# A change to a kernel

A Trainium2 kernel in raw Bass. Each change is traced through the code before it is run; then its result is given, and at the end why.

## The inputs

From the reference program:

~~~python
kernel_name = 'mk_xattn_ffn_d1_seqx_r4_ab06d1'
~~~

The reference program's inputs, by name, type and shape:

~~~text
x: float32 [4, 1024, 256]
ctx_1024: float32 [4, 64, 256]
mask_Bx1xSxS2_ik1: int32 [4, 1, 1024, 64]
L0_xattn_Wq: float32 [256, 256]
L0_xattn_bq: float32 [256]
L0_xattn_Wk: float32 [256, 16]
L0_xattn_bk: float32 [16]
L0_xattn_Wv: float32 [256, 16]
L0_xattn_bv: float32 [16]
L0_xattn_Wo: float32 [256, 256]
L0_xattn_bo: float32 [256]
L0_ffn_mix_kernel: float32 [3, 256]
L0_ffn_W1: float32 [9, 256, 64]
L0_ffn_b1: float32 [9, 64]
L0_ffn_W2: float32 [9, 64, 256]
L0_ffn_b2: float32 [9, 256]
L0_ffn_Wo1: float32 [256, 64]
L0_ffn_bo1: float32 [64]
L0_ffn_Wo2: float32 [64, 9]
L0_ffn_bo2: float32 [9]
L0_ffn_gamma: float32 [256]
L0_ffn_beta: float32 [256]
~~~

## The kernel

This version passes the check below. Parts that the changes do not touch are left out, as marked.

~~~python
from contextlib import ExitStack
import numpy as np
import concourse.bass as bass
from concourse import mybir
F32 = mybir.dt.float32
F32R = mybir.dt.float32r
BF16 = mybir.dt.bfloat16
I32 = mybir.dt.int32
ALU = mybir.AluOpType
ACT = mybir.ActivationFunctionType
AX = mybir.AxisListType
P = 128
B, S, D = 4, 1024, 256
SK = 64
H, DK = 16, 16
NPATH, DM = 9, 64
CH = 512
NJ = S // CH
NT = CH // P
KD = D // P
NQ = 4
NPAIR = H // 2
NM = 5
EPS = 1e-5
MASKED = -float(2.0 ** 100)
C_ID = 0
C_D4 = C_ID + P
C_IDK = C_D4 + 4 * SK
C_SEL = C_IDK + 4 * SK
C_E = C_SEL + NQ * 4 * SK
C_BC = C_E + NPAIR * 32
C_VM = C_BC + KD * NT * P
C_IO = C_VM + 32
C_N = C_IO + NPATH
# ... lines 35 to 52 left out
def layer_program(nc, x, ctx, mask, Wq, bq, Wk, bk, Wv, bv, Wo, bo, mixk, W1, b1, W2, b2,
                  Wo1, bo1, Wo2, bo2, gamma, beta, consts, out):
    with ExitStack() as stack:
        def sb(name, shape, dt=F32):
            return stack.enter_context(nc.sbuf_tensor(name, shape, dt))
        def sem(name):
            return stack.enter_context(nc.semaphore(name))
        stack.enter_context(nc.allow_non_contiguous_dma("biases, one value per partition"))
        cst = sb("cst", [P, C_N])
# ... lines 62 to 87 left out
        def ln_buffers(n):
            return (sb(f"st{n}", [P, NT, 2, 3]), sb(f"su{n}", [P, NT, 3]), sb(f"dm{n}", [P, NT]), sb(f"mu{n}", [P, NT]),
                    sb(f"va{n}", [P, NT]), sb(f"vb{n}", [P, NT]), sb(f"ve{n}", [P, NT]), sb(f"rs{n}", [P, NT]))
# ... lines 91 to 130 left out
        ps = stack.enter_context(nc.psum_tensor("ps", [P, 8, CH], F32))
        ident = cst[:, C_ID:C_ID + P]
        ps_b = ps[:, 2, 0:CH // 2].bitcast(BF16)
        s_ident, s_rows, s_cst = sem("identity_loaded"), sem("score_constants_loaded"), sem("other_constants_loaded")
        s_ctx, s_wk, s_wq = sem("context_loaded"), sem("key_value_weights_loaded"), sem("wq_loaded")
        s_wo_in, s_wf = sem("wo_loaded"), sem("ffn_weights_loaded")
        s_x = [sem(f"x_loaded{j}") for j in range(NJ)]
        s_m = [sem(f"mask_loaded{j}") for j in range(NJ)]
# ... lines 139 to 142 left out
        s_setup_pe, s_setup_v = sem("setup_products"), sem("setup_copies")
        s_km = sem("score_operands_built")
        s_ln1s, s_ln1h, s_ln1p = sem("ln1_stats"), sem("ln1_halves"), sem("ln1_var_parts")
        s_ln1v, s_ln1r, s_ln1b, s_ln1 = sem("ln1_var"), sem("ln1_rstd"), sem("ln1_bias"), sem("ln1_done")
        s_ln2s, s_ln2h, s_ln2p = sem("ln2_stats"), sem("ln2_halves"), sem("ln2_var_parts")
        s_ln2v, s_ln2r, s_ln2 = sem("ln2_var"), sem("ln2_rstd"), sem("ln2_done")
        s_ln3s, s_ln3h, s_ln3p = sem("ln3_stats"), sem("ln3_halves"), sem("ln3_var_parts")
        s_ln3v, s_ln3r, s_ln3 = sem("ln3_var"), sem("ln3_rstd"), sem("ln3_done")
        s_mb, s_xb = sem("mask_bias"), sem("x_plus_bo")
        s_mTp, s_mT = sem("maskT_in_psum"), sem("maskT_copied")
        s_mrow = sem("mask_rows_placed")
        s_xTp, s_xTh, s_xTl = sem("xT_in_psum"), sem("xT_hi"), sem("xT_lo")
        s_qp, s_qh, s_ql = sem("q_in_psum"), sem("q_hi"), sem("q_lo")
        s_sn, s_mx = sem("scores_for_max"), sem("max_taken")
        s_nmh, s_nm = sem("negmax_hi"), sem("negmax_split")
        s_nTp, s_nT, s_nrow = sem("negmaxT_in_psum"), sem("negmaxT_copied"), sem("negmax_rows_placed")
        s_st, s_e = sem("scoresT_in_psum"), sem("exp_done")
        s_o, s_dn, s_osb = sem("pv_in_psum"), sem("denominators_in_psum"), sem("pv_copied")
        s_rd, s_bc, s_oT = sem("denominators_inverted"), sem("inverse_spread"), sem("attn_normalised")
        s_wo, s_x1 = sem("wo_in_psum"), sem("x1_done")
        s_x2p, s_x2T = sem("x2T_in_psum"), sem("x2T_copied")
        s_mix1, s_mix2, s_xm = sem("mix_one_term"), sem("mix_two_terms"), sem("mixed")
        s_xmh, s_xml = sem("mixed_hi"), sem("mixed_lo")
        s_f, s_fa, s_fv = sem("ffn_slot_filled"), sem("ffn_slot_read_by_act"), sem("ffn_slot_read_by_dve")
        s_g1, s_g2, s_g3, s_g4, s_oh = sem("gate_scores"), sem("gate_max"), sem("gate_cand"), sem("gate_index"), sem("onehot")
        s_res, s_x1b, s_yg, s_yo = sem("ffn_residual"), sem("x1_plus_beta"), sem("times_gamma"), sem("out_ready")
        s_xh2f, s_sel, s_hh, s_hl = sem("xh2_kept"), sem("path_selected"), sem("selected_hi"), sem("selected_lo")
        s_out = [sem(f"out_stored{j}") for j in range(NJ)]
        def at(b, per_row, n):
            return b * per_row + n
        xr = x.rearrange("b (j k p) d -> p b j k d", p=P, k=NT)
        outr = out.rearrange("b (j k p) d -> p b j k d", p=P, k=NT)
        mr = mask.rearrange("b o (j k p) s -> p (b o) j k s", p=P, k=NT)
        def halves(par):
            return (slice(0, 64), slice(64, 128)) if par == 0 else (slice(64, 128), slice(0, 64))
        def row_broadcast(vec, n, parts=P):
            return vec.rearrange("(o n) -> o n", o=1).broadcast_to([parts, n])
        USES = ["h4", "h0", "h1", "gate", "h2", "h3", "rep0", "rep1", "rep2", "rep3", "rep4", "w2a", "w2b"]
        NU = len(USES)
        BY_ACT = [u in ("h4", "h0", "h1", "h2", "h3") for u in USES]
        NFA, NFV = sum(BY_ACT), NU - sum(BY_ACT)
        def slot(j, u):
            n = j * NU + USES.index(u)
            return n, 6 + n % 2
        def reads_before(n, by_act):
            return sum(BY_ACT[i % NU] == by_act for i in range(n))
        block = stack.enter_context(nc.Block())
        @block.sync
        def _(sp):
            def load(dst, src, s):
                sp.dma_start(dst, src).then_inc(s, 16)
            load(ident, consts[:, C_ID:C_ID + P], s_ident)
            load(xin[:, 0], xr[:, 0, 0], s_x[0])
            load(min_[:, 0], mr[:, 0, 0], s_m[0])
            load(cst[:, C_D4:C_E], consts[:, C_D4:C_E], s_rows)
            def twice(rows):
                return rows.rearrange("p (o t) -> p o t", o=1).broadcast_to([rows.shape[0], 2, CH])
            def place_mask(b, j):
                sp.wait_ge(s_st, at(b, NJ * NPAIR, j * NPAIR))
                sp.wait_ge(s_mT, at(b, NJ, j + 1))
                for par in range(2):
                    _, mrow = halves(par)
                    sp.dma_start(qh[mrow, par::2, :].bitcast(F32), twice(mT[mrow, :])).then_inc(s_mrow, 16)
            def place_maxima(b, j):
                sp.wait_ge(s_nT, at(b, NJ, j + 1))
                for par in range(2):
                    r0 = halves(par)[1].start
                    sp.dma_start(ql[r0:r0 + 32, par::2, :].bitcast(F32), twice(nmT)).then_inc(s_nrow, 16)
            def next_inputs(b, j):
                sp.wait_ge(s_ln1, at(b, NJ, j + 1))
                sp.wait_ge(s_xb, at(b, NJ, j + 1))
                sp.dma_start(xin[:, j], xr[:, b + 1, j]).then_inc(s_x[j], 16)
                sp.wait_ge(s_mb, at(b, NJ, j + 1))
                sp.dma_start(min_[:, j], mr[:, b + 1, j]).then_inc(s_m[j], 16)
            def store(b, j):
                sp.wait_ge(s_yo, 1 + at(b, NJ, j + 1))
                sp.dma_start(outr[:, b, j], y[:, :, :]).then_inc(s_out[j], 16)
            def row(r, feed_forward, more):
                for j in range(NJ):
                    front = (r, 1) if j == 0 else (r + 1, 0)
                    if j == 0 or more:
                        place_mask(*front)
                    if more:
                        next_inputs(r, j)
                    if not feed_forward and j == 0:
                        load_ffn_weights()
                    if j == 0 or more:
                        place_maxima(*front)
                    if feed_forward:
                        store(r - 1, j)
            def load_ffn_weights():
                for c in range(KD):
                    load(w1_32[:, c, 0:NPATH * DM].rearrange("p (n m) -> p n m", n=NPATH),
                         W1[:, c * P:(c + 1) * P, :].rearrange("n p m -> p n m"), s_wf)
                load(w1_32[:, :, NPATH * DM:], Wo1.rearrange("(c p) m -> p c m", p=P), s_wf)
                load(w2_32[:, 0:4, :], W2[0:8].rearrange("(t a) m d -> (a m) t d", a=2), s_wf)
                load(w2_32[0:DM, 4, :], W2[8], s_wf)
                load(w2_32[DM:DM + NPATH, 4, :], b2, s_wf)
                load(wo2[DM:, :], Wo2, s_wf)
                load(b1s[:, 0:4], b1[0:8].rearrange("(t a) m -> (a m) t", a=2), s_wf)
                load(b1s[0:DM, 4:5], b1[8].rearrange("(m o) -> m o", o=1), s_wf)
                load(b1s[DM:, 4:5], bo1.rearrange("(m o) -> m o", o=1), s_wf)
                load(bo2s[:, :], row_broadcast(bo2, NPATH), s_wf)
                load(mks[:, :, :], mixk.rearrange("t (c p) -> p t c", p=P), s_wf)
                load(gms[:, :], row_broadcast(gamma, D), s_wf)
                load(bts[:, :], row_broadcast(beta, D), s_wf)
            place_mask(0, 0)
            load(xin[:, 1], xr[:, 0, 1], s_x[1])
            load(min_[:, 1], mr[:, 0, 1], s_m[1])
            load(cst[:, C_E:], consts[:, C_E:], s_cst)
            load(bos[:, :], row_broadcast(bo, D), s_wo_in)
            load(wo[:, :, :], Wo.rearrange("(c p) n -> p c n", p=P), s_wo_in)
            place_maxima(0, 0)
            row(0, False, True)
            with sp.Fori(1, B - 1) as r:
                row(r, True, True)
            row(B - 1, True, False)
            for j in range(NJ):
                store(B - 1, j)
            for j in range(NJ):
                sp.wait_ge(s_out[j], 16 * B + (16 if j == NJ - 1 else 0))
        @block.tensor
        def _(pe):
            def two_pass(out_, lhs, rhs):
                for i in range(2):
                    for k in range(KD):
                        nc.tensor.matmul(out_, lhs[i](k), rhs(k), start=(i == 0 and k == 0), stop=False)
            def third_pass(out_, lhs, rhs):
                for k in range(KD):
                    mm = nc.tensor.matmul(out_, lhs(k), rhs(k), start=False, stop=(k == KD - 1))
                return mm
            def context_transposed():
                pe.wait_ge(s_ident, 16)
                pe.wait_ge(s_ctx, 16)
                for b in range(B):
                    for k in range(KD):
                        i = (k * B + b) * SK
                        mm = nc.tensor.transpose(ps[:, 3, i:i + SK], ctx_in[:, b, k * P:(k + 1) * P], ident[0:SK, 0:SK])
                mm.then_inc(s_setup_pe, 1)
            def keys_values():
                pe.wait_ge(s_setup_v, 2)
                pe.wait_ge(s_wk, 16 * WK_LOADS)
                for k in range(KD):
                    mm = nc.tensor.matmul(ps[:, 4, 0:B * SK].rearrange("p (b s) -> p b s", b=B), wk8[:, k, :],
                                          ctxT[:, k, :, 0, :], start=(k == 0), stop=(k == KD - 1))
                mm.then_inc(s_setup_pe, 1)
                for b in range(B):
                    for k in range(KD):
                        mm = nc.tensor.matmul(ps[:, 5, b * DK:(b + 1) * DK], ctxT[:, k, b, :, :], wv[:, k, :],
                                              start=(k == 0), stop=(k == KD - 1))
                mm.then_inc(s_setup_pe, 1)
            def t1(b, j, later=True):
                pe.wait_ge(s_mb, at(b, NJ, j + 1))
                pe.wait_ge(s_mx, at(b, NJ * NT, j * NT))
                for k in range(NT):
                    mm = nc.tensor.transpose(ps_b[:, k * P:(k + 1) * P], mb[:, k, :, :], ident_b[:, :])
                mm.then_inc(s_mTp, 1)
                pe.wait_ge(s_ln1, at(b, NJ, j + 1))
                pe.wait_ge(s_nT, at(b, NJ, j))
                for c in range(KD):
                    if later:
                        pe.wait_ge(s_x2T, at(b, NJ * KD, (j - 2) * KD + c + 1))
                    for k in range(NT):
                        mm = nc.tensor.transpose(ps[:, c, k * P:(k + 1) * P], xh1[:, k, c * P:(c + 1) * P], ident)
                    mm.then_inc(s_xTp, 1)
            def wq(b, j):
                pe.wait_ge(s_xTl, at(b, NJ, j + 1))
                for m in range(KD):
                    ms = slice(m * P, (m + 1) * P)
                    two_pass(ps[:, m, :], (lambda k: wqh[:, k, ms], lambda k: wql[:, k, ms]), lambda k: xTh[:, k, :])
                    third_pass(ps[:, m, :], lambda k: wqh[:, k, ms], lambda k: xTl[:, k, :]).then_inc(s_qp, 1)
            def scores_for_max(b, j, k):
                if k == 0:
                    pe.wait_ge(s_qh, at(b, NJ, j + 1))
                    pe.wait_ge(s_mrow, at(b, 32 * NJ, 32 * (j + 1)))
                    pe.wait_ge(s_km, at(b, 3, 3))
                    pe.wait_ge(s_mT, at(b, NJ, j + 1))
                    pe.wait_ge(s_rd, at(b, NJ, j))
                if k == 1:
                    pe.wait_ge(s_oT, at(b, NJ, j))
                if k >= 2:
                    pe.wait_ge(s_mx, at(b, NJ * NT, j * NT + k - 1))
                for q in range(NQ):
                    bank = 2 + 2 * (k % 2) + q // 2
                    mm = nc.tensor.matmul(ps[:, bank, (q % 2) * 256:(q % 2 + 1) * 256],
                                          qh[:, q, k * P:(k + 1) * P], kmh[:, q % 2, :],
                                          start=True, stop=True)
                mm.then_inc(s_sn, 1)
            def negmax_transposed(b, j):
                pe.wait_ge(s_nm, at(b, NJ, j + 1))
                pe.wait_ge(s_ql, at(b, NJ, j + 1))
                pe.wait_ge(s_x1, at(b, 2 * NJ, 2 * j))
                for k in range(NT):
                    mm = nc.tensor.transpose(ps[0:32, 0, k * P:(k + 1) * P], nm[:, k, :].bitcast(F32), ident)
                mm.then_inc(s_nTp, 1)
            def scores_transposed(b, j, front):
                if front:
                    pe.wait_ge(s_mT, at(b, NJ, j + 2))
                pe.wait_ge(s_nrow, at(b, 32 * NJ, 32 * (j + 1)))
                pe.wait_ge(s_mx, at(b, NJ * NT, (j + 1) * NT))
                for p in range(NPAIR):
                    q, c = p // 2, slice((p % 2) * P, (p % 2 + 1) * P)
                    bank = 2 + p % 4
                    if p >= 4 and p % 2 == 0:
                        pe.wait_ge(s_e, at(b, NJ * 4, j * 4 + p // 2 - 1))
                    nc.tensor.matmul(ps[:, bank, :], kmh[:, q % 2, c], qh[:, q, :], start=True, stop=False)
                    nc.tensor.matmul(ps[:, bank, :], kml[:, q % 2, c], qh[:, q, :], start=False, stop=False)
                    nc.tensor.matmul(ps[:, bank, :], kms[:, q, c], ql[:, q, :],
                                     start=False, stop=True).then_inc(s_st, 1)
            def pv(b, j, front, f):
                o = 0 if f else 6
                if not f:
                    pass
                elif front:
                    pe.wait_ge(s_ql, at(b, NJ, j + 2))
                else:
                    pe.wait_ge(s_x2T, at(b, NJ * KD, j * KD))
                for half in range(2):
                    pe.wait_ge(s_e, at(b, NJ * 4, j * 4 + 2 * half + 2))
                    for p in range(4):
                        mm = nc.tensor.matmul(ps[32 * p:32 * p + 32, o + half, :], vd[:, :], e[:, 4 * half + p, :],
                                              start=True, stop=True)
                mm.then_inc(s_o, 1)
                for p in range(NPAIR):
                    for k in range(NT):
                        mm = nc.tensor.matmul(ps[32 * k:32 * k + 32, 2, 0:P], cst[:, C_E + 32 * p:C_E + 32 * p + 32],
                                              e[:, p, k * P:(k + 1) * P], start=(p == 0), stop=(p == NPAIR - 1))
                mm.then_inc(s_dn, 1)
            def spread(b, j):
                pe.wait_ge(s_rd, at(b, NJ, j + 1))
                for c in range(KD):
                    for k in range(NT):
                        w = C_BC + (c * NT + k) * P
                        mm = nc.tensor.matmul(ps[:, 4 + c, k * P:(k + 1) * P], cst[:, w:w + P], rD[:, :],
                                              start=True, stop=True)
                mm.then_inc(s_bc, 1)
            def project_out(b, j, tiles, front):
                if tiles[0] == 0:
                    if front:
                        pe.wait_ge(s_ql, at(b, NJ, j + 2))
                    pe.wait_ge(s_osb, at(b, NJ, j + 1))
                    pe.wait_ge(s_oT, at(b, NJ, j + 1))
                for k in tiles:
                    for c in range(KD):
                        mm = nc.tensor.matmul(ps[:, k // 2, (k % 2) * D:(k % 2 + 1) * D], osb[:, c, k * P:(k + 1) * P],
                                              wo[:, c, :], start=(c == 0), stop=(c == KD - 1))
                mm.then_inc(s_wo, 1)
            def t2(b, j, front):
                if front:
                    pe.wait_ge(s_nT, at(b, NJ, j + 2))
                pe.wait_ge(s_ln2, at(b, NJ, j + 1))
                for c in range(KD):
                    for k in range(NT):
                        mm = nc.tensor.transpose(ps[:, c, k * P:(k + 1) * P], xh2[:, j, k, c * P:(c + 1) * P], ident)
                    mm.then_inc(s_x2p, 1)
            def take_slot(b, j, u):
                n, bank = slot(j, u)
                before = n - 2
                by_act = BY_ACT[before % NU]
                if by_act:
                    pe.wait_ge(s_fa, at(b, NJ * NFA, reads_before(before + 1, True)))
                elif before < 0:
                    pe.wait_ge(s_fv, 1 + at(b, NJ * NFV, 0))
                else:
                    pe.wait_ge(s_fv, 1 + at(b, NJ * NFV, reads_before(before + 1, False)))
                return ps[:, bank, :]
            def w1(b, j, m):
                o = take_slot(b, j, f"h{m}")
                js, ms = slice(j * CH, (j + 1) * CH), slice(m * P, (m + 1) * P)
                pe.wait_ge(s_xmh, at(b, NJ * KD, (j + 1) * KD))
                two_pass(o, (lambda k: w1h[:, k, ms], lambda k: w1l[:, k, ms]), lambda k: xmh[:, k, js])
                pe.wait_ge(s_xml, at(b, NJ * KD, (j + 1) * KD))
                third_pass(o, lambda k: w1h[:, k, ms], lambda k: xml[:, k, js]).then_inc(s_f, 1)
            def gate(b, j):
                o = take_slot(b, j, "gate")
                pe.wait_ge(s_fa, at(b, NJ * NFA, j * NFA + 1))
                for k in range(NT):
                    mm = nc.tensor.matmul(o[:, k * NPATH:(k + 1) * NPATH], thT[DM:, k * P:(k + 1) * P],
                                          wo2[DM:, :], start=True, stop=True)
                mm.then_inc(s_f, 1)
            def rep(b, j, m):
                o = take_slot(b, j, f"rep{m}")
                if m == 0:
                    pe.wait_ge(s_oh, at(b, NJ, j + 1))
                for k in range(NT):
                    ks = slice(k * P, (k + 1) * P)
                    for a in range(2):
                        p = 2 * m + a
                        if p < NPATH:
                            sel = oh[:, k, p:p + 1].broadcast_to([P, DM])
                            mm = nc.tensor.matmul(o[a * DM:(a + 1) * DM, ks], sel, ident_b[:, :], start=True, stop=True)
                        else:
                            mm = nc.tensor.matmul(o[DM:DM + NPATH, ks], oh[:, k, 0:NPATH], ident_b[:, :],
                                                  start=True, stop=True)
                mm.then_inc(s_f, 1)
            def w2_product(b, j, i):
                o = take_slot(b, j, ("w2a", "w2b")[i])
                for k in (2 * i, 2 * i + 1):
                    ks, n = slice(k * P, (k + 1) * P), 0
                    for h, w in ((hmh, w2h), (hmh, w2l), (hml, w2h)):
                        for m in range(NM):
                            if n < NM and k == 0:
                                pe.wait_ge(s_hh, at(b, NJ * NM, j * NM + m + 1))
                            if h is hml and k == 0:
                                pe.wait_ge(s_hl, 1 + at(b, NJ * NM, j * NM + m + 1))
                            r = P if m < 4 else DM + NPATH
                            n += 1
                            mm = nc.tensor.matmul(o[:, (k % 2) * D:(k % 2 + 1) * D], h[0:r, m, ks], w[0:r, m, :],
                                                  start=(n == 1), stop=(n == 3 * NM))
                mm.then_inc(s_f, 1)
            def step(n, front, f, after):
                if n:
                    scores_transposed(*n, front)
                if front:
                    wq(*front)
                if f:
                    w1(*f, 4)
                    w1(*f, 0)
                    w1(*f, 1)
                    gate(*f)
                if n:
                    pv(*n, front, f)
                if f:
                    w1(*f, 2)
                    w1(*f, 3)
                    rep(*f, 0)
                if n:
                    spread(*n)
                if f:
                    rep(*f, 1)
                if front:
                    scores_for_max(*front, 0)
                if f:
                    rep(*f, 2)
                if front:
                    scores_for_max(*front, 1)
                if f:
                    rep(*f, 3)
                if front:
                    scores_for_max(*front, 2)
                if n:
                    project_out(*n, (0, 1), front)
                if f:
                    rep(*f, 4)
                if front:
                    scores_for_max(*front, 3)
                if n:
                    project_out(*n, (2, 3), front)
                if f:
                    w2_product(*f, 0)
                if front:
                    negmax_transposed(*front)
                if f:
                    w2_product(*f, 1)
                if n:
                    t2(*n, front)
                if after:
                    t1(*after, bool(n))
            context_transposed()
            pe.wait_ge(s_id, 1)
            t1(0, 0, False)
            keys_values()
            pe.wait_ge(s_wqh, 1)
            pe.wait_ge(s_wql, 1)
            pe.wait_ge(s_setup_v, 5)
            pe.wait_ge(s_cst, 16)
            pe.wait_ge(s_wo_in, 32)
            step(None, (0, 0), None, (0, 1))
            step((0, 0), (0, 1), None, (1, 0))
            step((0, 1), (1, 0), None, (1, 1))
            for done in (s_w1h, s_w1l, s_w2h, s_w2l):
                pe.wait_ge(done, 1)
            with pe.Fori(1, B - 1) as r:
                step((r, 0), (r, 1), (r - 1, 0), (r + 1, 0))
                step((r, 1), (r + 1, 0), (r - 1, 1), (r + 1, 1))
            step((B - 1, 0), (B - 1, 1), (B - 2, 0), None)
            step((B - 1, 1), None, (B - 2, 1), None)
            step(None, None, (B - 1, 0), None)
            step(None, None, (B - 1, 1), None)
        @block.scalar
        def _(act):
            def load(dst, src, s):
                act.dma_start(dst, src).then_inc(s, 16)
            load(ctx_in, ctx.rearrange("b s d -> s b d"), s_ctx)
            load(wk[:, :, :], Wk.rearrange("(c p) n -> p c n", p=P), s_wk)
            load(wv[:, :, :], Wv.rearrange("(c p) n -> p c n", p=P), s_wk)
            load(bks[:, :], bk.rearrange("(h p o) -> h p o", h=1, o=1).broadcast_to([P // DK, DK, 1]), s_wk)
            load(bvs[:, :], row_broadcast(bv, DK), s_wk)
            load(wq32, Wq.rearrange("(c p) n -> p c n", p=P), s_wq)
            load(bqs[:, :], bq.rearrange("(c p) -> p c", p=P), s_wq)
            def wq_high():
                act.wait_ge(s_wq, 32)
                nc.scalar.activation(wqh[:, :, :], wq32, ACT.Copy).then_inc(s_wqh, 1)
            def split_ffn_weights():
                act.wait_ge(s_wf, 16 * WF_LOADS)
                nc.scalar.activation(w1h[:, :, :], w1_32, ACT.Copy).then_inc(s_w1h, 1)
                nc.scalar.activation(w2h[:, 0:4, :], w2_32[:, 0:4, :], ACT.Copy)
                r = DM + NPATH
                nc.scalar.activation(w2h[0:r, 4, :], w2_32[0:r, 4, :], ACT.Copy).then_inc(s_w2h, 1)
            def copies_t1(b, j):
                act.wait_ge(s_mTp, at(b, NJ, j + 1))
                act.wait_ge(s_mrow, at(b, 32 * NJ, 32 * j))
                nc.scalar.activation(mT[:, :], ps_b, ACT.Copy).then_inc(s_mT, 1)
                act.wait_ge(s_qp, at(b, NJ * KD, j * KD))
                for c in range(KD):
                    act.wait_ge(s_xTp, at(b, NJ * KD, j * KD + c + 1))
                    nc.scalar.activation(xTh[:, c, :], ps[:, c, :], ACT.Copy).then_inc(s_xTh, 1)
            def q_hi(b, j):
                act.wait_ge(s_st, at(b, NJ * NPAIR, j * NPAIR))
                for m in range(KD):
                    act.wait_ge(s_qp, at(b, NJ * KD, j * KD + m + 1))
                    for par in range(2):
                        r, _ = halves(par)
                        a = nc.scalar.activation(qh[r, 2 * m + par, :], ps[r, m, :], ACT.Identity, bias=bqs[r, m:m + 1])
                a.then_inc(s_qh, 1)
            def maxima(b, j):
                act.wait_ge(s_nTp, at(b, NJ, j + 1))
                act.wait_ge(s_nrow, at(b, 32 * NJ, 32 * j))
                nc.scalar.activation(nmT, ps[0:32, 0, :], ACT.Copy).then_inc(s_nT, 1)
            def softmax_exp(b, j):
                act.wait_ge(s_dn, at(b, NJ, j))
                for i in range(4):
                    act.wait_ge(s_st, at(b, NJ * NPAIR, j * NPAIR + 2 * i + 2))
                    bank = 2 + 2 * (i % 2)
                    nc.scalar.activation(e[:, 2 * i:2 * i + 2, :], ps[:, bank:bank + 2, :], ACT.Exp).then_inc(s_e, 1)
            def pv_copy(b, j, f):
                act.wait_ge(s_o, at(b, NJ, j + 1))
                act.wait_ge(s_wo, at(b, 2 * NJ, 2 * j))
                o = 0 if f else 6
                nc.scalar.activation(osb[:, :, :], ps[:, o:o + 2, :], ACT.Copy).then_inc(s_osb, 1)
            def copy_t2(b, j):
                act.wait_ge(s_xm, at(b, NJ * KD, 0))
                for c in range(KD):
                    act.wait_ge(s_x2p, at(b, NJ * KD, j * KD + c + 1))
                    nc.scalar.activation(x2T[:, c, 1 + j * CH:1 + (j + 1) * CH], ps[:, c, :], ACT.Copy).then_inc(s_x2T, 1)
            def layernorm1_apply(b, j):
                act.wait_ge(s_xTp, at(b, NJ * KD, j * KD))
                act.wait_ge(s_ln1b, at(b, NJ, j + 1))
                for k in range(NT):
                    a = nc.scalar.activation(xh1[:, k, :], xin[:, j, k, :], ACT.Identity,
                                             bias=ln1[5][:, k:k + 1], scale=ln1[7][:, k:k + 1])
                a.then_inc(s_ln1, 1)
            def mixed_hi(b, j):
                for c in range(KD):
                    act.wait_ge(s_xm, at(b, NJ * KD, j * KD + c + 1))
                    nc.scalar.activation(xmh[:, c, j * CH:(j + 1) * CH], xm[:, c, :], ACT.Copy).then_inc(s_xmh, 1)
            def hidden(b, j, m):
                n, bank = slot(j, f"h{m}")
                act.wait_ge(s_f, at(b, NJ * NU, n + 1))
                if m == 4:
                    act.wait_ge(s_hl, 1 + at(b, NJ * NM, j * NM))
                    nc.scalar.activation(hs[0:DM, 4, :], ps[0:DM, bank, :], ACT.Identity, bias=b1s[0:DM, 4:5])
                    nc.scalar.activation(thT[DM:, :], ps[DM:, bank, :], ACT.Tanh, bias=b1s[DM:, 4:5]).then_inc(s_fa, 1)
                else:
                    nc.scalar.activation(hs[:, m, :], ps[:, bank, :], ACT.Identity, bias=b1s[:, m:m + 1]).then_inc(s_fa, 1)
            def keep_xh2(b, j):
                act.wait_ge(s_yg, 1 + at(b, NJ, j))
                nc.scalar.activation(xh2f[:, :, :], xh2[:, j], ACT.Copy).then_inc(s_xh2f, 1)
            def selected_hi(b, j, m):
                act.wait_ge(s_fv, 1 + at(b, NJ * NFV, j * NFV + m + 2))
                if m < 4:
                    nc.scalar.activation(hmh[:, m, :], hs[:, m, :], ACT.Copy).then_inc(s_hh, 1)
                else:
                    r = DM + NPATH
                    nc.scalar.activation(hmh[0:r, 4, :], h4s[0:r, :], ACT.Copy).then_inc(s_hh, 1)
            def step(n, front, f, after):
                if n:
                    softmax_exp(*n)
                if f and f[1] == 0 and n:
                    mixed_hi(*f)
                if front:
                    q_hi(*front)
                if f:
                    hidden(*f, 4)
                    hidden(*f, 0)
                    hidden(*f, 1)
                if f and f[1] == 0 and n:
                    mixed_hi(f[0], 1)
                if n:
                    pv_copy(*n, f)
                if f:
                    hidden(*f, 2)
                    hidden(*f, 3)
                    keep_xh2(*f)
                if after:
                    layernorm1_apply(*after)
                if f:
                    for m in range(NM):
                        selected_hi(*f, m)
                if f and f[1] == 0 and not n:
                    mixed_hi(f[0], 1)
                if n and n[1] == 0 and not f:
                    split_ffn_weights()
                if front:
                    maxima(*front)
                if n:
                    copy_t2(*n)
                if n and not front:
                    mixed_hi(n[0], 0)
                if after:
                    copies_t1(*after)
# ... lines 644 to 660 left out
        def _(dve):
            v = nc.vector
            def memsets():
                v.memset(x2T[:, :, 0:1], 0.0).then_inc(s_fv, 1)
                v.memset(x2T[:, :, S + 1:S + 2], 0.0)
                v.memset(oh[:, :, :], 0.0)
            def transposed_context_copied():
                dve.wait_ge(s_wk, 16 * WK_LOADS)
                v.tensor_copy(wk8[:, :, :].rearrange("p c (h d) -> p c h d", h=8),
                              wk[:, :, :].rearrange("p c (h d) -> p c h d", h=1).broadcast_to([P, KD, 8, DK])).then_inc(s_setup_v, 1)
                dve.wait_ge(s_setup_pe, 1)
                for a in range(2):
                    ins = v.tensor_copy(ctxT[:, :, :, a, :], ps[:, 3, :].rearrange("p (c b s) -> p c b s", c=KD, b=B))
                ins.then_inc(s_setup_v, 1)
# ... lines 675 to 686 left out
            def constant_rows():
                dve.wait_ge(s_rows, 16)
                for q in range(NQ):
                    _, m = halves(q % 2)
                    v.tensor_copy(kms[m, q, :], cst[m, C_SEL + q * 256:C_SEL + (q + 1) * 256])
                for par in range(2):
                    _, m = halves(par)
                    a = v.tensor_copy(kmh[m, par, :], cst[m, C_IDK:C_IDK + 256])
                a.then_inc(s_kc, 1)
            def wq_lo():
                dve.wait_ge(s_wqh, 1)
                v.tensor_tensor(wql[:, :, :], wq32, wqh[:, :, :].bitcast(F32), ALU.subtract).then_inc(s_wql, 1)
            def ffn_weights_lo():
                dve.wait_ge(s_w1h, 1)
                v.tensor_tensor(w1l[:, :, :], w1_32, w1h[:, :, :].bitcast(F32), ALU.subtract).then_inc(s_w1l, 1)
                dve.wait_ge(s_w2h, 1)
                v.tensor_tensor(w2l[:, 0:4, :], w2_32[:, 0:4, :], w2h[:, 0:4, :].bitcast(F32), ALU.subtract)
                r = DM + NPATH
                v.tensor_tensor(w2l[0:r, 4, :], w2_32[0:r, 4, :], w2h[0:r, 4, :].bitcast(F32),
                                ALU.subtract).then_inc(s_w2l, 1)
                dve.wait_ge(s_w2l, 1)
                v.memset(hs[DM:, 4, :], 1.0).then_inc(s_ones, 1)
            def finish(b, j):
                c = at(b, NJ, j + 1)
                dve.wait_ge(s_ln3, c)
                dve.wait_ge(s_out[0], 16 * B)
                v.tensor_tensor(y[:, :, :], xh2f[:, :, :], gms[:, :].rearrange("p (k d) -> p k d", k=1).broadcast_to([P, NT, D]),
                                ALU.mult).then_inc(s_yg, 1)
                dve.wait_ge(s_yg, 1 + c)
                dve.wait_ge(s_x1b, c)
                v.tensor_tensor(y[:, :, :], y[:, :, :], x1b[:, :, :], ALU.add).then_inc(s_yo, 1)
            def row_stats(src, ln, tiles):
                for k in tiles:
                    a = v.bn_stats(ln[0][:, k].rearrange("p a c -> p (a c)"), src(k))
                return a
# ... lines 722 to 734 left out
            def stats(src, ln, sems, count, sign=1.0):
                row_stats(src, ln, range(NT)).then_inc(sems[0], 1)
                variance(ln, sems, count, count, sign)
            def normalise(dst, src, ln, s_r, s_done, count):
                dve.wait_ge(s_r, count)
                for k in range(NT):
                    a = v.tensor_scalar(dst(k), src(k), ln[3][:, k:k + 1], ln[7][:, k:k + 1], ALU.subtract, ALU.mult)
                a.then_inc(s_done, 1)
            def layernorm1_stats(b, j):
                c = at(b, NJ, j + 1)
                dve.wait_ge(s_x[j], at(b, 16, 16))
                stats(lambda k: xin[:, j, k, :], ln1, (s_ln1s, s_ln1h, s_ln1p, s_ln1v), c, -1.0)
                dve.wait_ge(s_m[j], at(b, 16, 16))
                dve.wait_ge(s_mTp, at(b, NJ, j))
                v.tensor_scalar(mb[:, :, :, :], min_[:, j].rearrange("p k (a s) -> p k a s", a=1).broadcast_to([P, NT, 2, SK]),
                                0, MASKED, ALU.is_equal, ALU.mult).then_inc(s_mb, 1)
            def x_lo(b, j):
                dve.wait_ge(s_qp, at(b, NJ * KD, j * KD))
                for c in range(KD):
                    dve.wait_ge(s_xTh, at(b, NJ * KD, j * KD + c + 1))
                    a = v.tensor_tensor(xTl[:, c, :], ps[:, c, :], xTh[:, c, :].bitcast(F32), ALU.subtract)
                a.then_inc(s_xTl, 1)
            def q_lo(b, j):
                dve.wait_ge(s_qh, at(b, NJ, j + 1))
                for m in range(KD):
                    for par in range(2):
                        r, _ = halves(par)
                        a = v.scalar_tensor_tensor(out=ql[r, 2 * m + par, :], in0=ps[r, m, :], scalar=bqs[r, m:m + 1],
                                                   in1=qh[r, 2 * m + par, :].bitcast(F32), op0=ALU.add, op1=ALU.subtract)
                a.then_inc(s_ql, 1)
            def take_max(b, j, k):
                dve.wait_ge(s_sn, at(b, NJ * NT, j * NT + k + 1))
                bank = 2 + 2 * (k % 2)
                v.tensor_reduce(mx[:, k, :].rearrange("p (a h) -> p a h", a=2),
                                ps[:, bank:bank + 2, :].rearrange("p a (h s) -> p a h s", s=SK),
                                AX.X, ALU.max).then_inc(s_mx, 1)
            def negate_max(b, j):
                dve.wait_ge(s_mx, at(b, NJ * NT, (j + 1) * NT))
                v.tensor_scalar(nm[:, :, 0:H], mx[:, :, :], -1.0, None, ALU.mult).then_inc(s_nmh, 1)
                dve.wait_ge(s_nmh, at(b, NJ, j + 1))
                v.scalar_tensor_tensor(out=nm[:, :, H:2 * H], in0=mx[:, :, :], scalar=-1.0,
                                       in1=nm[:, :, 0:H].bitcast(F32), op0=ALU.mult, op1=ALU.subtract).then_inc(s_nm, 1)
            def invert(b, j):
                dve.wait_ge(s_dn, at(b, NJ, j + 1))
                v.reciprocal(rD[:, :], ps[:, 2, 0:P]).then_inc(s_rd, 1)
            def attn_normalise(b, j):
                dve.wait_ge(s_bc, at(b, NJ, j + 1))
                dve.wait_ge(s_osb, at(b, NJ, j + 1))
                v.tensor_tensor(osb[:, :, :], osb[:, :, :], ps[:, 4:6, :], ALU.mult).then_inc(s_oT, 1)
            def x1_stats(b, j, half):
                c = at(b, NJ, j + 1)
                h = slice(2 * half, 2 * half + 2)
                dve.wait_ge(s_xb, c)
                dve.wait_ge(s_wo, at(b, 2 * NJ, 2 * j + half + 1))
                v.tensor_tensor(x1[:, j, h, :], ps[:, half, :].rearrange("p (k d) -> p k d", d=D), x1[:, j, h, :],
                                ALU.add).then_inc(s_x1, 1)
                dve.wait_ge(s_x1, at(b, 2 * NJ, 2 * j + half + 1))
                row_stats(lambda k: x1[:, j, k, :], ln2, (2 * half, 2 * half + 1)).then_inc(s_ln2s, 1)
                if half:
                    variance(ln2, (s_ln2s, s_ln2h, s_ln2p, s_ln2v), c, 2 * c)
            def layernorm2_apply(b, j, f):
                c = at(b, NJ, j + 1)
                if f:
                    dve.wait_ge(s_xh2f, at(f[0], NJ, f[1] + 1))
                normalise(lambda k: xh2[:, j, k, :], lambda k: x1[:, j, k, :], ln2, s_ln2r, s_ln2, c)
# ... lines 800 to 814 left out
            def mixed_lo(b, j):
                for c in range(KD):
                    dve.wait_ge(s_xmh, at(b, NJ * KD, j * KD + c + 1))
                    js = slice(j * CH, (j + 1) * CH)
                    v.tensor_tensor(xml[:, c, js], xm[:, c, :], xmh[:, c, js].bitcast(F32), ALU.subtract).then_inc(s_xml, 1)
# ... lines 820 to 830 left out
                def per_tile(t):
                    return t[:, :].rearrange("p (k n) -> p k n", n=1).broadcast_to([P, NT, NPATH])
# ... lines 833 to 839 left out
            def select(b, j, m, n):
                use, bank = slot(j, f"rep{m}")
                dve.wait_ge(s_fa, at(b, NJ * NFA, j * NFA + min(m + 2, NFA)))
                dve.wait_ge(s_f, at(b, NJ * NU, use + 1))
                r = P if m < 4 else DM + NPATH
                dst = hs[:, m, :] if m < 4 else h4s[0:r, :]
                v.tensor_tensor(dst, hs[0:r, m, :], ps[0:r, bank, :], ALU.mult).then_inc(s_fv, 1)
                if not n and m > 2:
                    selected_lo(b, j, m - 3)
            def selected_lo(b, j, m):
                dve.wait_ge(s_hh, at(b, NJ * NM, j * NM + m + 1))
                r = P if m < 4 else DM + NPATH
                src = hs[:, m, :] if m < 4 else h4s[0:r, :]
                v.tensor_tensor(hml[0:r, m, :], src, hmh[0:r, m, :].bitcast(F32), ALU.subtract).then_inc(s_hl, 1)
            def residual_stats(b, j):
                c = at(b, NJ, j + 1)
                dve.wait_ge(s_xh2f, c)
                for i, u in enumerate(("w2a", "w2b")):
                    n, bank = slot(j, u)
                    dve.wait_ge(s_f, at(b, NJ * NU, n + 1))
                    v.tensor_tensor(xh2f[:, 2 * i:2 * i + 2, :], xh2f[:, 2 * i:2 * i + 2, :],
                                    ps[:, bank, :].rearrange("p (k d) -> p k d", d=D), ALU.add).then_inc(s_fv, 1)
                    dve.wait_ge(s_fv, 1 + at(b, NJ * NFV, (j + 1) * NFV - 1 + i))
                    row_stats(lambda k: xh2f[:, k, :], ln3, (2 * i, 2 * i + 1)).then_inc(s_ln3s, 1)
                variance(ln3, (s_ln3s, s_ln3h, s_ln3p, s_ln3v), c, 2 * c)
            def layernorm3_apply(b, j):
                c = at(b, NJ, j + 1)
                normalise(lambda k: xh2f[:, k, :], lambda k: xh2f[:, k, :], ln3, s_ln3r, s_ln3, c)
            def step(n, front, f, after):
                if after and n and not f:
                    layernorm1_stats(*after)
                if front:
                    q_lo(*front)
                if f:
                    argmax(*f)
                if f and f[1] == 0 and n:
                    mix(f[0], 1)
                if after and (f or not n):
                    layernorm1_stats(*after)
                if n:
                    invert(*n)
                if f:
                    select(*f, 0, n)
                if n:
                    attn_normalise(*n)
                if f:
                    select(*f, 1, n)
                if front:
                    take_max(*front, 0)
                if f:
                    select(*f, 2, n)
                if front:
                    take_max(*front, 1)
                if f:
                    select(*f, 3, n)
                if front:
                    take_max(*front, 2)
                if n:
                    x1_stats(*n, 0)
                if f:
                    select(*f, 4, n)
                if front:
                    take_max(*front, 3)
                    negate_max(*front)
                if f and not n:
                    selected_lo(*f, 2)
                    selected_lo(*f, 3)
                    selected_lo(*f, 4)
                if n:
                    x1_stats(*n, 1)
                    layernorm2_apply(*n, f)
                if f and f[1] == 0 and not n:
                    mix(f[0], 1)
                    mixed_lo(f[0], 1)
                if f:
                    residual_stats(*f)
                if n and not front:
                    mix(n[0], 0)
                    mixed_lo(n[0], 0)
                if after:
                    x_lo(*after)
                if f:
                    layernorm3_apply(*f)
                if n and n[1] == NJ - 1 and front:
                    if not f:
                        dve.wait_ge(s_wf, 16 * WF_LOADS)
                    mix(n[0], 0)
                    mixed_lo(n[0], 0)
            layernorm1_stats(0, 0)
            dve.wait_ge(s_ident, 16)
            v.tensor_copy(ident_b[:, :], ident).then_inc(s_id, 1)
            memsets()
            transposed_context_copied()
            constant_rows()
            wq_lo()
            x_lo(0, 0)
            keys_values()
            step(None, (0, 0), None, (0, 1))
            step((0, 0), (0, 1), None, (1, 0))
            ffn_weights_lo()
            step((0, 1), (1, 0), None, (1, 1))
            with dve.Fori(1, B - 1) as r:
                step((r, 0), (r, 1), (r - 1, 0), (r + 1, 0))
                step((r, 1), (r + 1, 0), (r - 1, 1), (r + 1, 1))
            step((B - 1, 0), (B - 1, 1), (B - 2, 0), None)
            step((B - 1, 1), None, (B - 2, 1), None)
            step(None, None, (B - 1, 0), None)
            step(None, None, (B - 1, 1), None)
            finish(B - 1, 1)
        @block.gpsimd
        def _(pool):
            g = nc.gpsimd
            g.memset(halfneg[:, :], -0.5).then_inc(s_init, 1)
            g.memset(kml[:, :, :].bitcast(F32), 0.0)
            g.memset(ql[:, :, :].bitcast(F32), 0.0).then_inc(s_init, 1)
            g.memset(unused[:, 0:1], 0.0).then_inc(s_yg, 1)
            g.memset(unused[:, 1:2], 0.0).then_inc(s_yo, 1)
            g.memset(unused[:, 2:3], 0.0).then_inc(s_out[1], 16)
            g.memset(unused[:, 3:4], 0.0).then_inc(s_hl, 1)
            def operands(b):
                pool.wait_ge(s_st, at(b, NJ * NPAIR, 0))
                def keys(src, rows):
                    k = src[rows, bass.ds(b, 1), :]
                    return k.broadcast_to([64, 4, SK])
                def d4(rows):
                    return cst[rows, C_D4:C_D4 + 256].rearrange("p (h s) -> p h s", h=4)
                def to(dst, rows, i):
                    return dst[rows, i, :].rearrange("p (h s) -> p h s", h=4)
                for par in range(2):
                    r, _ = halves(par)
                    g.tensor_tensor(to(kmh, r, par), keys(khi[:, :, :].bitcast(F32), r), d4(r), ALU.mult)
                    g.tensor_tensor(to(kml, r, par), keys(klo, r), d4(r), ALU.mult)
                    for q in (par, par + 2):
                        a = g.tensor_tensor(to(kms, r, q), keys(khi[:, :, :].bitcast(F32), r), d4(r), ALU.mult)
                    a.then_inc(s_km, 1)
                    pool.wait_ge(s_km, at(b, 3, par + 1))
            def value_operand(b):
                pool.wait_ge(s_dn, at(b, NJ, 0))
                g.tensor_tensor(vd[:, :].rearrange("p (h d) -> p h d", h=2), vall[:, bass.ds(b, 1), :].broadcast_to([P, 2, DK]),
                                cst[:, C_VM:C_VM + 32].rearrange("p (h d) -> p h d", h=2), ALU.mult).then_inc(s_km, 1)
            def rstd(ln, s_v, s_r, c):
                pool.wait_ge(s_v, c)
                g.tensor_tensor(ln[7][:, :], ln[6][:, :], halfneg[:, :], ALU.pow).then_inc(s_r, 1)
            def rstd1(b, j):
                c = at(b, NJ, j + 1)
                rstd(ln1, s_ln1v, s_ln1r, c)
                pool.wait_ge(s_ln1r, c)
                g.tensor_tensor(ln1[5][:, :], ln1[3][:, :], ln1[7][:, :], ALU.mult).then_inc(s_ln1b, 1)
            def add_bo(b, j, f):
                if f:
                    pool.wait_ge(s_x1b, at(f[0], NJ, f[1] + 1))
                pool.wait_ge(s_x[j], at(b, 16, 16))
                g.tensor_tensor(x1[:, j], xin[:, j], bos[:, :].rearrange("p (k d) -> p k d", k=1).broadcast_to([P, NT, D]),
                                ALU.add).then_inc(s_xb, 1)
            def add_beta(b, j):
                pool.wait_ge(s_yo, 1 + at(b, NJ, j))
                g.tensor_tensor(x1b[:, :, :], x1[:, j], bts[:, :].rearrange("p (k d) -> p k d", k=1).broadcast_to([P, NT, D]),
                                ALU.add).then_inc(s_x1b, 1)
            def mixed_lo(b, j):
                for c in range(KD):
                    pool.wait_ge(s_xmh, at(b, NJ * KD, j * KD + c + 1))
                    js = slice(j * CH, (j + 1) * CH)
                    g.tensor_tensor(xml[:, c, js], xm[:, c, :], xmh[:, c, js].bitcast(F32), ALU.subtract).then_inc(s_xml, 1)
            def finish(b, j):
                c = at(b, NJ, j + 1)
                pool.wait_ge(s_ln3, c)
                if j == 0:
                    pool.wait_ge(s_out[1], at(b, 16, 16))
                else:
                    pool.wait_ge(s_out[0], at(b, 16, 16))
                g.tensor_tensor(y[:, :, :], xh2f[:, :, :], gms[:, :].rearrange("p (k d) -> p k d", k=1).broadcast_to([P, NT, D]),
                                ALU.mult).then_inc(s_yg, 1)
                pool.wait_ge(s_yg, 1 + c)
                pool.wait_ge(s_x1b, c)
                g.tensor_tensor(y[:, :, :], y[:, :, :], x1b[:, :, :], ALU.add).then_inc(s_yo, 1)
            def selected_lo(b, j, m):
                pool.wait_ge(s_hh, at(b, NJ * NM, j * NM + m + 1))
                r = P if m < 4 else DM + NPATH
                src = hs[:, m, :] if m < 4 else h4s[0:r, :]
                g.tensor_tensor(hml[0:r, m, :], src, hmh[0:r, m, :].bitcast(F32), ALU.subtract).then_inc(s_hl, 1)
            def step(n, front, f, after):
                if f:
                    add_beta(*f)
                if n:
                    add_bo(*n, f)
                if front and front[1] == 0:
                    operands(front[0])
                if f and f[1] == 0 and n:
                    mixed_lo(f[0], 1)
                if after:
                    rstd1(*after)
                if front and front[1] == 0:
                    value_operand(front[0])
                if f and n:
                    for m in range(NM):
                        selected_lo(*f, m)
                if n:
                    rstd(ln2, s_ln2v, s_ln2r, at(n[0], NJ, n[1] + 1))
                if f:
                    rstd(ln3, s_ln3v, s_ln3r, at(f[0], NJ, f[1] + 1))
                if f and (n or f[1] == 0):
                    finish(*f)
            pool.wait_ge(s_init, 2)
            rstd1(0, 0)
            pool.wait_ge(s_wo_in, 32)
            pool.wait_ge(s_setup_v, 5)
            pool.wait_ge(s_kc, 1)
            step(None, (0, 0), None, (0, 1))
            step((0, 0), (0, 1), None, (1, 0))
            pool.wait_ge(s_wf, 16 * WF_LOADS)
            step((0, 1), (1, 0), None, (1, 1))
            with pool.Fori(1, B - 1) as r:
                step((r, 0), (r, 1), (r - 1, 0), (r + 1, 0))
                step((r, 1), (r + 1, 0), (r - 1, 1), (r + 1, 1))
            step((B - 1, 0), (B - 1, 1), (B - 2, 0), None)
            step((B - 1, 1), None, (B - 2, 1), None)
            step(None, None, (B - 1, 0), None)
            step(None, None, (B - 1, 1), None)
WK_LOADS = 4
WF_LOADS = KD + 1 + 4 + 3 + 4
_PREFIX = ("L0_xattn_", "L0_ffn_")
_ATTN = ["Wq", "bq", "Wk", "bk", "Wv", "bv", "Wo", "bo"]
_FFN = ["mix_kernel", "W1", "b1", "W2", "b2", "Wo1", "bo1", "Wo2", "bo2", "gamma", "beta"]
def kernel(**inputs):
    from concourse import bacc
    from concourse.bass_utils import run_bass_kernel_spmd
    nc = bacc.Bacc("TRN2", target_bir_lowering=False, num_devices=1)
    names = ["x", "ctx_1024", "mask_Bx1xSxS2_ik1"] + [_PREFIX[0] + n for n in _ATTN] + [_PREFIX[1] + n for n in _FFN]
    arrays = {n: np.ascontiguousarray(inputs[n]) for n in names}
    arrays["constants"] = constants()
    args = [nc.dram_tensor(f"in_{n}", a.shape, mybir.dt.from_np(a.dtype), kind="ExternalInput").ap()
            for n, a in arrays.items()]
    out = nc.dram_tensor("out_0", (B, S, D), F32, kind="ExternalOutput").ap()
    layer_program(nc, *args, out)
    r = run_bass_kernel_spmd(nc, [{f"in_{n}": a for n, a in arrays.items()}], core_ids=[0])
    return r.results[0]["out_0"]
~~~

## The check

Each version is built for the chip and then run in the instruction-level simulator with its race detector on. The run must end, and the outputs must be finite and agree with the reference within bounds. A version can fail by a data race, a semaphore race, a deadlock, NaN or inf, wrong values, a read of memory that it has not written, or a refusal by the build. The simulator fills memory that was never written with NaN and refuses most reads of bytes that still belong to an earlier tile.

## Change 1, to the kernel above

~~~diff
--- before.py
+++ after.py
@@ -220,9 +220,11 @@
             def row(r, feed_forward, more):
                 for j in range(NJ):
                     front = (r, 1) if j == 0 else (r + 1, 0)
+                    if more and not feed_forward:
+                        next_inputs(r, j)
                     if j == 0 or more:
                         place_mask(*front)
-                    if more:
+                    if more and feed_forward:
                         next_inputs(r, j)
                     if not feed_forward and j == 0:
                         load_ffn_weights()
@@ -315,7 +317,7 @@
                 if k == 0:
                     pe.wait_ge(s_qh, at(b, NJ, j + 1))
                     pe.wait_ge(s_mrow, at(b, 32 * NJ, 32 * (j + 1)))
-                    pe.wait_ge(s_km, at(b, 3, 3))
+                    pe.wait_ge(s_km, at(b, 3, 2))
                     pe.wait_ge(s_mT, at(b, NJ, j + 1))
                     pe.wait_ge(s_rd, at(b, NJ, j))
                 if k == 1:
@@ -351,6 +353,7 @@
                                      start=False, stop=True).then_inc(s_st, 1)
             def pv(b, j, front, f):
                 o = 0 if f else 6
+                pe.wait_ge(s_km, at(b, 3, 3))
                 if not f:
                     pass
                 elif front:
@@ -505,9 +508,9 @@
             pe.wait_ge(s_wqh, 1)
             pe.wait_ge(s_wql, 1)
             pe.wait_ge(s_setup_v, 5)
+            step(None, (0, 0), None, (0, 1))
             pe.wait_ge(s_cst, 16)
             pe.wait_ge(s_wo_in, 32)
-            step(None, (0, 0), None, (0, 1))
             step((0, 0), (0, 1), None, (1, 0))
             step((0, 1), (1, 0), None, (1, 1))
             for done in (s_w1h, s_w1l, s_w2h, s_w2l):
@@ -974,6 +977,7 @@
                     a.then_inc(s_km, 1)
                     pool.wait_ge(s_km, at(b, 3, par + 1))
             def value_operand(b):
+                pool.wait_ge(s_cst, 16)
                 pool.wait_ge(s_dn, at(b, NJ, 0))
                 g.tensor_tensor(vd[:, :].rearrange("p (h d) -> p h d", h=2), vall[:, bass.ds(b, 1), :].broadcast_to([P, 2, DK]),
                                 cst[:, C_VM:C_VM + 32].rearrange("p (h d) -> p h d", h=2), ALU.mult).then_inc(s_km, 1)
@@ -1041,10 +1045,10 @@
                     finish(*f)
             pool.wait_ge(s_init, 2)
             rstd1(0, 0)
-            pool.wait_ge(s_wo_in, 32)
             pool.wait_ge(s_setup_v, 5)
             pool.wait_ge(s_kc, 1)
             step(None, (0, 0), None, (0, 1))
+            pool.wait_ge(s_wo_in, 32)
             step((0, 0), (0, 1), None, (1, 0))
             pool.wait_ge(s_wf, 16 * WF_LOADS)
             step((0, 1), (1, 0), None, (1, 1))
~~~

### Trace

1. Hunks in order.
   - SP `row`: in `row(0, False, True)`, `next_inputs(r, j)` moves ahead of `place_mask(*front)`. It touches xin, min_, qh, `s_x`, `s_m`, `s_mrow`.
   - PE `scores_for_max`: the `s_km` threshold goes from 3b+3 to 3b+2.
   - PE `pv`: a new wait for `s_km` at 3b+3, guarding vd.
   - PE prologue: the `s_cst` and `s_wo_in` waits move behind the first step.
   - Pool `value_operand`: a new wait `s_cst` 16, before `cst[:, C_VM:...]`.
   - Pool prologue: `s_wo_in` 32 moves behind the first step.

2. Can SP now stall at `next_inputs(0, 0)`? It needs `s_ln1` 1, `s_xb` 1 and `s_mb` 1. The `s_xb` increment is `add_bo(0, 0)`, first in Pool's second step. Before it come `operands(0)`, `rstd1(0, 1)`, `value_operand(0)` and `s_wo_in` 32. The x1, mask, cst, bos and wo loads are all issued before `row`. `rstd1(0, 1)` needs DVE statistics, which wait for `s_x[1]` 16, `s_m[1]` 16 and `s_mTp` 1. None needs `place_mask(0, 1)`, so SP moves on.

3. The j=1 trip is `next_inputs(0, 1)`, then `place_mask(1, 0)`. It needs `s_xb` 2, from Pool's third step. Pool first needs `s_ln1v` 3, hence x and mask of (1,0), already requested by `next_inputs(0, 0)`. It also needs `s_ln2v` 1, hence `project_out(0, 0)`, which PE issues around `scores_for_max(0, 1, k)`. Those need `s_mrow` 64 from `place_mask(0, 1)`, issued in the j=0 trip. `s_wf` is fed by `load_ffn_weights()`, also issued there. `place_maxima(0, 1)` needs `s_nT` 2, which PE and ACT reach in that same step. Nothing on this path needs mask rows (1,0), so no cycle forms.

4. Does the earlier load overwrite live bytes? xin[:, j] is read by the DVE statistics, by ACT `layernorm1_apply` and by Pool `add_bo`. `s_ln1` j+1 covers the first two, the statistics through `s_ln1b`; `s_xb` j+1 covers the third. min_ is read by the mb product, closed by `s_mb`. The second increment of each `s_x[j]` follows Pool's wait at 16 through `s_xb`, and each `s_m[j]` follows DVE's through `s_mb`. `load_ffn_weights` keeps the same predecessors, and qh rows keep their `s_st` wait: 8 for (0,1), 16 for (1,0).

5. What does `s_km` 3b+2 prove? `operands` increments after par 0, waits 3b+1, increments after par 1 and waits 3b+2; `value_operand` makes 3b+3. The Trainium skill's GPSIMD page says each Q7 core takes its instructions in turn and completion requires all eight. The par 1 increment therefore follows every kmh, kml and kms product. `scores_for_max` reads qh and kmh only. The kml and kms readers in `scores_transposed` come later on PE.

6. vd is then read only in `pv`. pv(0,0) waits 3; pv(0,1) waits 3, possibly after Pool has advanced toward 5, which still satisfies it. In the loop, r=1 waits 6 and r=2 waits 9; pv(3,1) waits 12. Pool totals four batches of three, 12. Can Pool overwrite vd early? `value_operand(b+1)` waits `s_dn` 2b+2, raised after pv(b,1). Its new wait sits after that batch's `s_km` 3b+2, and PE reaches pv(b,1) needing only 3b+3, so there is no circular wait.

7. Does the weaker wait drop other cover? Between the second and third increments Pool may run `rstd1(after)`; its consumer is ACT through `s_ln1b`, and `t1` waits `s_ln1`. `mixed_lo(f[0], 1)` falls in steps with f[1]=0, whose front is (r,1), without operands. `w1` waits `s_xml` anyway.

8. The first PE step is `wq(0, 0)`, four `scores_for_max(0, 0, k)`, `negmax_transposed(0, 0)` and `t1(0, 1, False)`. These read wqh, wql, xTh, xTl, qh, kmh, nm, mb, xh1 and identities. No operand is wo or cst from C_E. Both new wait positions precede step ((0,0),...), where denominators, `spread` and `project_out` begin. Banks 4 and 5 remain behind `s_setup_v` 5.

9. Pool's first step reads D4 constants, behind `s_kc` and thus `s_rows`; khi, klo and vall, behind `s_setup_v` 5; and C_VM, now behind `s_cst` 16. bos is first read in `add_bo(0, 0)`, after `s_wo_in` 32. The ql memset precedes DVE `q_lo(0, 0)` through `s_init` 2, `rstd1(0, 0)`, `s_ln1` and PE. It precedes `place_maxima(0, 0)` through `s_km` 2.

10. The allocations and the bodies of `keys_values`, `mix` and `variance` are partly left out, so buffer sharing there stays unjudged. Riskiest is PE's read of vd without the old score wait; `pe.wait_ge(s_km, at(b, 3, 3))` in `pv` closes it. The printed lines leave no fault, and the forecast is a pass.

Verdict before the run: it passes the check (chance of passing: 90 in 100).

### Result

The version passed the check.

## Why change 1 passed

A near version failed with a data race:

~~~text
RaceCondition: Single-core race (core 0)
READ(cst) without proper synchronization with prior op WRITE(cst) that updates other_constants_loaded to 16, but this READ only waited on other_constants_loaded >= 0. The prior op is SDMA packets on HWDGE queue of SP (qSPDynamicHW) engines 0,1,2,3,4,5,6,7,8,9,10,11,12,13,14,15 (#8 on engine 0).
Prior Instruction I-62 :  SP DMACopy out=[dt.float32@cst_set+1664:[[2985, 128], [1, 1321]]] in=[dt.float32@in_constants_set+1664:[[2985, 128], [1, 1321]]] queue=qSPDynamicHW mode=Copy oob_is_err=True cce_op=AluOpType.bypass single_packet=False ant_dge_precooked=True  update:S[other_constants_loaded]+=16
[cut]
~~~

From that version to this one:

~~~diff
--- before.py
+++ after.py
@@ -978,4 +978,5 @@
                     pool.wait_ge(s_km, at(b, 3, par + 1))
             def value_operand(b):
+                pool.wait_ge(s_cst, 16)
                 pool.wait_ge(s_dn, at(b, NJ, 0))
                 g.tensor_tensor(vd[:, :].rearrange("p (h d) -> p h d", h=2), vall[:, bass.ds(b, 1), :].broadcast_to([P, 2, DK]),
~~~

The easiest place to break was Pool's first read of `cst[:, C_VM:C_VM + 32]`. In the kernel before the change, `pool.wait_ge(s_wo_in, 32)` stood ahead of `step(None, (0, 0), None, (0, 1))`. SP issues the bos and wo loads after `load(cst[:, C_E:], consts[:, C_E:], s_cst)`. The Trainium skill's DMA page says a semaphore increment lands only after every earlier write from that SDMA engine, so 32 also covered the constants.

The change moves that wait behind the first step. For b = 0, `pool.wait_ge(s_dn, at(b, NJ, 0))` asks only for 0. `s_kc` covers the earlier `s_rows` load, which ends at C_E.

The near version differs only by lacking `pool.wait_ge(s_cst, 16)`. Its message names the write to `cst` from column 1664, 1321 columns wide, and a read that waited on `other_constants_loaded >= 0`. C_E is 1664 and C_VM is 2944, inside that write. The cut message does not name the reader; it is likely the product in `value_operand`. The restored line orders that read after the full 16.

The deciding rule, which the message shows for this read, is that a read of bytes loaded on SP's queue needs a wait that covers the load. The pass covers the simulator; a chip was not run.

The trace in hindsight. The forecast was right. Step 9 decided it: it places C_VM "now behind `s_cst` 16" and bos after `s_wo_in` 32. Step 6 is false in one number: for `value_operand(b+1)` it says "that batch's `s_km` 3b+2", but that batch's second increment gives 3(b+1)+2 = 3b+5. Its conclusion stands. Steps 2 and 3 also ask too much for `s_ln1v`: in `layernorm1_stats`, `stats` comes before the waits for `s_m[j]` and `s_mTp`, so `rstd1(0, 1)` and `s_ln1v` 3 need the x load of their own tile but not its mask. Those waits guard the mb product that follows, and both no-stall conclusions stand. Step 10 ranked the vd read as riskiest, while the near run failed on `cst`. Steps 8 and 9 lean on `s_setup_v` 5, whose last increments are in the left-out `keys_values`. The pass settles, for the simulator, the doubts about a stall in `next_inputs` and about `s_km` 3b+2.

To carry over. When a prologue wait is moved behind a step, list every load it covered, including earlier loads on the same queue under another semaphore, and check that each reader in that step has its own covering wait. Evaluate the remaining waits at b = 0, where a threshold of 0 orders nothing.
